# A change to a kernel

A Trainium2 kernel in raw Bass. Each change is traced through the code before it is run; then its result is given, and at the end why.

## The inputs

From the reference program:

~~~python
kernel_name = 'mk_gnn_ffn_d4_gnn_r32_4947c1'
~~~

The reference program's inputs, by name, type and shape:

~~~text
x: float32 [3125, 256]
src: int32 [50000]
dst: int32 [50000]
edge_weight: float32 [50000]
node_vec: float32 [3125]
L0_gnn_W: float32 [256, 256]
L0_ffn_gate_w: float32 [256, 8]
L0_ffn_gate_b: float32 [8]
L0_ffn_w1: float32 [8, 256, 1024]
L0_ffn_b1: float32 [8, 1024]
L0_ffn_w2: float32 [8, 1024, 256]
L0_ffn_b2: float32 [8, 256]
L1_gnn_W: float32 [3, 256, 256]
L1_gnn_b: float32 [3, 256]
L1_ffn_Wr: float32 [256, 8]
L1_ffn_W1s: float32 [256, 1024]
L1_ffn_b1s: float32 [1024]
L1_ffn_W2s: float32 [1024, 256]
L1_ffn_b2s: float32 [256]
L1_ffn_W1p: float32 [8, 256, 1024]
L1_ffn_b1p: float32 [8, 1024]
L1_ffn_W2p: float32 [8, 1024, 256]
L1_ffn_b2p: float32 [8, 256]
L2_gnn_W: float32 [256, 256]
L2_gnn_b: float32 [256]
L2_gnn_gamma: float32 [256]
L2_gnn_beta: float32 [256]
L2_ffn_router_w1: float32 [256, 128]
L2_ffn_router_b1: float32 [128]
L2_ffn_router_w2: float32 [128, 6]
L2_ffn_router_b2: float32 [6]
L2_ffn_expert_w1: float32 [6, 256, 256]
L2_ffn_expert_b1: float32 [6, 256]
L2_ffn_expert_w2: float32 [6, 256, 256]
L2_ffn_expert_b2: float32 [6, 256]
L2_ffn_expert_w3: float32 [6, 256, 256]
L2_ffn_expert_b3: float32 [6, 256]
L3_gnn_gat_w: float32 [256, 256]
L3_gnn_gat_a_src: float32 [4, 64]
L3_gnn_gat_a_tgt: float32 [4, 64]
L3_gnn_gat_b: float32 [256]
L3_gnn_ln_local_g: float32 [256]
L3_gnn_ln_local_b: float32 [256]
L3_gnn_ln_global_g: float32 [256]
L3_gnn_ln_global_b: float32 [256]
L3_gnn_ln2_g: float32 [256]
L3_gnn_ln2_b: float32 [256]
L3_gnn_in_proj_w: float32 [512, 256]
L3_gnn_conv_w: float32 [256, 4]
L3_gnn_conv_b: float32 [256]
L3_gnn_x_proj_w: float32 [48, 256]
L3_gnn_dt_proj_w: float32 [256, 16]
L3_gnn_dt_proj_b: float32 [256]
L3_gnn_A_log: float32 [256, 16]
L3_gnn_D_param: float32 [256]
L3_gnn_out_proj_w: float32 [256, 256]
L3_gnn_wl: float32 [256, 256]
L3_gnn_wg: float32 [256, 256]
L3_gnn_ff1_w: float32 [512, 256]
L3_gnn_ff1_b: float32 [512]
L3_gnn_ff2_w: float32 [256, 512]
L3_gnn_ff2_b: float32 [256]
L3_ffn_W1: float32 [256, 1024]
L3_ffn_b1: float32 [1024]
L3_ffn_Wg: float32 [1024, 8]
L3_ffn_bg: float32 [8]
L3_ffn_Wd: float32 [8, 1024, 256]
L3_ffn_bd: float32 [8, 256]
~~~

## The kernel

This version passes the check below. Parts that the changes do not touch are left out, as marked.

~~~python
from contextlib import ExitStack
import concourse.bass as bass
from concourse import mybir
ALU = mybir.AluOpType
ACT = mybir.ActivationFunctionType
F32 = mybir.dt.float32
BF16 = mybir.dt.bfloat16
I32 = mybir.dt.int32
U32 = mybir.dt.uint32
U16 = mybir.dt.uint16
F16 = mybir.dt.float16
F32R = mybir.dt.float32r
AX_X = mybir.AxisListType.X
RMAX = bass.bass_isa.ReduceOp.max
P = 128
N_NODES = 3125
D = 256
KD = D // P
NT = (N_NODES + P - 1) // P
NP = NT * P
LAST = N_NODES - (NT - 1) * P
G = 5
NG = NT // G
# ... lines 24 to 26 left out
RING = 16
HALF = RING // 2
ST = (SLOT_TILES + RING - 1) // RING * RING
SP_ = ST + RING
# ... lines 31 to 34 left out
HEADS, STATES, TAPS, RANK = 4, 16, 4, 16
CH = 400
NCH = NP // CH
TC = 640
NTC = NP // TC
STEP = RING // 2
STEPS = ST // STEP
ROW = D + HEADS
DEAD = NP - 1
PARTS = 3
ds, ts = bass.ds, bass.ts
# ... lines 46 to 61 left out
    def sb(self, name, shape, dt=F32):
        return self.ctx.enter_context(self.nc.sbuf_tensor(f"{self.name}_{name}", shape, dt))
# ... lines 64 to 71 left out
class RowDma:
    values = {}
    def __init__(self, nc, j, each):
        self.sem = nc.row_dma[j]
        self.start = self.values.get(j, 0)
        self.values[j] = self.start + each
    def wait(self, eng, count):
        eng.wait_ge(self.sem, self.start + count)
class Chain:
    def __init__(self, eng, sem):
        self.eng, self.sem, self.n = eng, sem, 0
    def __call__(self, ins):
        self.n += 1
        ins.then_inc(self.sem, 1)
# ... lines 86 to 90 left out
COLUMNS = 4
SCATTERED = 240
def load_constants(nc, k, edges):
    with Phase(nc, "init") as ph:
# ... lines 95 to 97 left out
        with nc.Block() as b:
# ... lines 99 to 105 left out
            def _(v):
# ... lines 107 to 116 left out
                v.tensor_scalar(k.lastmask[:, :], k.pnum[:, :], float(LAST), None, ALU.is_lt).then_inc(dv, 1)
# ... lines 118 to 139 left out
class SecondList:
    def __init__(self, nc, k, lists, rec):
        self.nc, self.k, self.lists, self.rec, self.issued = nc, k, lists, rec, 0
    def begin(self, ph, columns):
        first = self.issued
        self.columns = range(first, first + columns)
        self.counts = [sum(c // HALF % 2 == h for c in range(columns)) for h in range(2)]
        self.placed = [RowDma(self.nc, RING + h, 16 * self.counts[h]) for h in range(2)]
        self.onward = ph.sem("sl_onward")
        self.issued += columns
        self.sent = 0
    def fill(self, g, ph):
        gi, kl, _, _ = self.lists
        empty, cleared = ph.sb("sl_empty", [P, ST, 2], I32), ph.sem("sl_cleared")
        self.filled = RowDma(self.nc, 3, 16)
        g.memset(gi[:, ST:SP_], 0)
        g.memset(kl[:, ST:SP_], -1.0)
        g.memset(empty[:, :, 0], DEAD).then_inc(cleared, 1)
        g.memset(empty[:, :, 1].bitcast(F32), -1.0).then_inc(cleared, 1)
        g.wait_ge(cleared, 2)
        g.dma_start(self.rec.rearrange("(p t) w -> p (t w)", p=P), empty[:, :, :].rearrange("p t w -> p (t w)")).then_inc(self.filled.sem, 16)
        self.filled.wait(g, 16)
    def scatter(self, g, columns):
        k = self.k
        for n in range(self.sent, self.sent + columns):
            h, c = n // HALF % 2, self.columns[n]
            if n % HALF == 0 and n >= RING:
                self.placed[h].wait(g, 16 * HALF * (n // RING))
# ... lines 168 to 170 left out
    def finish(self, g):
        for placed, n in zip(self.placed, self.counts):
            placed.wait(g, 16 * n)
    def collect(self, g, ph):
        gi, kl, _, _ = self.lists
        got, back = ph.sb("sl_got", [P, ST, 2], I32), RowDma(self.nc, 3, 16)
# ... lines 177 to 180 left out
def sort_edges(nc, k, x, keys, wt, ns, by_src, by_dst, rec, vrow_dram, table, eps=1e-5):
    with Phase(nc, "es") as ph:
        xld, filled, back, vst = ph.sems("xld", 2, "hardware"), ph.sem("filled", "hardware"), ph.sem("back", "hardware"), ph.sem("vst", "hardware")
        stored = ph.sems("stored", G, "hardware")
        columns = [sum(c // HALF % 2 == h for c in range(SCATTERED)) for h in range(2)]
        placed, passed = [RowDma(nc, RING + h, 16 * columns[h]) for h in range(2)], ph.sem("passed")
        prepared, copied, dve, slots, split_keys = (ph.sem(n) for n in ("prepared", "copied", "dve", "slots", "split"))
        hot, ranked, counts, offsets, weighed, summed, marked, owned = (ph.sems(n, 2) for n in ("hot", "ranked", "counts", "offsets", "weighed", "summed", "marked", "owned"))
        oh_ready, used, hi_ready, lo_ready, away, drawn, moved_on = (ph.sem(n) for n in ("oh", "used", "hi", "lo", "away", "drawn", "onward"))
        valued, vturned, measured, rooted, root, rowed = (ph.sem(n) for n in ("valued", "vturned", "stats", "rooted", "root", "rowed"))
        C = EC - SCATTERED
# ... lines 192 to 216 left out
        with nc.Block() as b:
            @b.sync
            def _(sp):
                sp.dma_start(k.x[0:LAST, NT - 1, :], x[(NT - 1) * P:N_NODES, :]).then_inc(xld[1], 16)
                sp.wait_ge(prepared, 3)
                sp.dma_start(rec.rearrange("(p t) w -> p (t w)", p=P), empty[:, :, :].rearrange("p t w -> p (t w)")).then_inc(filled, 16)
                sp.dma_start(k.x[:, 0:NT - 1, :], x[0:(NT - 1) * P, :].rearrange("(t p) d -> p t d", p=P)).then_inc(xld[0], 16)
                for t in range(NT):
                    sp.wait_ge(rowed, t + 1)
                    sp.dma_start(table[ts(t, P), :], stage[:, t % G, :]).then_inc(stored[t % G], 16)
# ... lines 227 to 236 left out
            def _(g):
# ... lines 238 to 247 left out
                g.wait_ge(filled, 16)
                g.wait_ge(slots, 1)
                for c in range(SCATTERED):
                    if c % HALF == 0 and c >= RING:
                        placed[c // HALF % 2].wait(g, 16 * HALF * (c // RING))
# ... lines 253 to 255 left out
            def _(v):
# ... lines 257 to 264 left out
                def rank_step(q, j):
                    if j < NT:
                        v.tensor_scalar(oh[:, j, :], hi[:, q, :], k.iota[0:EP, j:j + 1], None, ALU.is_equal).then_inc(hot[q], 1)
# ... lines 268 to 270 left out
                def count(q):
# ... lines 272 to 274 left out
                    v.sem_inc(counts[q], 1)
# ... lines 276 to 301 left out
                def high_hots(n):
# ... lines 303 to 305 left out
                    v.tensor_tensor(ohhi[:, ts(n % HIGH, CHUNK), :], k.iota[0:EP, 0:NT].unsqueeze(1).broadcast_to([EP, CHUNK, NT]),
                                    spread(hi[:, n * CHUNK // EC, cols], NT), ALU.is_equal).then_inc(hi_ready, 1)
                def column(i):
                    at, col = i % COLUMNS, SCATTERED + i
# ... lines 310 to 313 left out
                    v.tensor_scalar(ohw[:, at, :], k.iota[0:EP, 0:P], lane[:, col:col + 1], wt[:, col:col + 1], ALU.is_equal, ALU.mult).then_inc(oh_ready, 1)
# ... lines 315 to 327 left out
                v.sem_inc(slots, 1)
# ... lines 329 to 342 left out
                for i in range(2, C):
# ... lines 344 to 384 left out
                    elif NORM0 < i <= NORM0 + NT:
# ... lines 386 to 388 left out
                        v.tensor_scalar(stage[:, t % G, :], k.x[:, t, :], mean[:, t:t + 1], rstd[:, t:t + 1], ALU.subtract, ALU.mult).then_inc(rowed, 1)
# ... lines 390 to 444 left out
            def _(pe):
                def offset(q):
                    pe.wait_ge(counts[q], 1)
# ... lines 448 to 454 left out
                def own(q):
# ... lines 456 to 465 left out
                def column(i):
# ... lines 467 to 486 left out
class NodeRanks:
# ... lines 488 to 494 left out
    def prepare(self, v):
        k = self.k
        v.memset(self.upto[:, 0:1], 0.0)
        v.tensor_tensor(self.earlier[:, :], k.ones[:, :], k.before[:, :], ALU.subtract).then_inc(self.ready, 1)
        v.wait_ge(self.ready, 1)
        v.tensor_tensor(self.earlier[:, :], self.earlier[:, :], k.ident[:, :], ALU.subtract).then_inc(self.ready, 1)
# ... lines 501 to 518 left out
def normalise(nc, name, k, scale=None, table=None, keep=False, dest=None, eps=1e-5, spill=None):
    with Phase(nc, name) as ph:
# ... lines 521 to 527 left out
        with nc.Block() as b:
            @b.vector
            def _(v):
# ... lines 531 to 547 left out
                with v.Fori(0, NG) as i:
                    for j in range(G):
# ... lines 550 to 554 left out
                        if dest is not None or table is not None:
                            v.tensor_scalar(stage[:, j, :], k.x[:, ds(t, 1), :].rearrange("p a d -> p (a d)"), mean[:, ds(t, 1)], rstd[:, ds(t, 1)],
                                            ALU.subtract, ALU.mult).then_inc(ready, 1)
# ... lines 558 to 561 left out
            def _(a):
                a.wait_ge(dve, NT + 7)
                a.activation(rstd[:, :], var[:, :], ACT.Sqrt).then_inc(root, 1)
                if dest is not None:
                    with a.Fori(0, NG) as i:
                        for j in range(G):
                            a.wait_ge(tdone[j], i + 1)
                            a.copy(dest[:, :, ds((i * G + j) * P, P)], pt[:, j, 0:D].rearrange("p (k n) -> p k n", k=KD)).then_inc(evac[j], 1)
# ... lines 570 to 593 left out
def load_tiles(eng, registers, own, first):
    eng.load(registers, own[0:1, ds(first, len(registers))])
    return [eng.snap(r, min_val=0, max_val=NT - 1) for r in registers]
class Tally:
    ROWS = 3
    GROUPS = 2 * (ST // RING) * ROWS
    WIDE = 4 * P
    BANKS = (NP + WIDE - 1) // WIDE
    BLANK = ST
    RING = 3
    EXACT = 4096
    MOST = 16
    SPARE = 64
    SHOWN = SPARE + MOST
# ... lines 608 to 614 stand in the diff
    MOST, SPARE, SHOWN = Tally.MOST, Tally.SPARE, Tally.SHOWN
    iters = ST // RING
    PAIRS = tuple((j, j + 1) for j in range(0, HALF, 2))
    TURN = ROWS * BANKS
    STEPS_BEFORE = tuple(TURN * (c + 1) // len(PAIRS) for c in range(len(PAIRS)))
    AHEAD = ((1, (0, 1, 2)),), ((2, (0, 1)),), ((2, (2,)), (3, (0,))), ((3, (1, 2)),)
    LAG = 2
    with Phase(nc, "at") as ph:
        staged, landed, passed = ph.sem("staged"), ph.row_dmas(RING, 16 * iters), ph.sem("passed")
        oh_ready, summed, added = ph.sem("oh"), ph.sem("summed"), ph.sem("added")
        chain, drawn, cleared, hot, counted, taken, numbered, stepped = (ph.sem(n) for n in ("chain", "drawn", "cleared", "hot", "counted", "taken", "numbered", "stepped"))
        stored, zeroed, crowded, ranked = ph.sems("stored", R, "hardware"), ph.sem("zeroed", "hardware"), ph.sem("crowded"), ph.sem("ranked")
        ix, near_by = ph.sb("ix", [P, RING], U32), ph.sb("near_by", [P, 2, RING])
        rows, oh = ph.sb("rows", [P, RING, D]), ph.sb("oh", [P, RING, P])
        heavy, order, lanes = ph.sb("heavy", [P, NT]), ph.sb("order", [P, NT]), ph.sb("lanes", [P, 1])
        which, prod, found = ph.sb("which", [P, NT, MOST]), ph.sb("prod", [P, NT, MOST]), ph.sb("found", [P, 3, SHOWN])
        ids, diag, base = ph.sb("ids", [P, 3, NT]), ph.sb("diag", [NT, NT]), ph.sb("base", [P, 2])
        number, near = ph.sb("number", [P, LEFT], I32), ph.sb("near", [P, LEFT], F16)
        part = ph.sb("part", [P, SP_], I32)
        right, left, none = (ph.sb(n, [P, SP_]) for n in ("right", "left", "none"))
        place, begun, slot = (ph.sb(n, [NT, SLOTS]) for n in ("place", "begun", "slot"))
        groups_i, groups, first, end, shift, final = (ph.sb(n, [NT, 1], I32 if n == "groups_i" else F32) for n in ("groups_i", "groups", "first", "end", "shift", "final"))
        column = ph.sb("column", [1, SLOTS], I32)
        ohr, ohl = ph.sb("ohr", [P, ROWS, ROWS, WIDE], BF16), ph.sb("ohl", [P, ROWS, ROWS, LEFT], BF16)
        new = k.y_raw[:, 0:ROWS * NP // 2].bitcast(U16).rearrange("p (u n) -> p u n", u=ROWS)
        snap = ph.sb("snap", [P, R, NP], U16)
        pc = ph.ps("pc", [P, BANKS + 1, 512])
        pm, sums = pc[:, BANKS, 0:P], (pc[:, BANKS, 0:D], pc[:, BANKS, D:2 * D])
        begin, spans = k.span[:, 0:1], k.span[:, 1:2]
        with nc.Block() as b:
            @b.gpsimd
            def _(g):
                g.iota(number[:, :], pattern=[[1, LEFT]], base=0, channel_multiplier=0).then_inc(numbered, 1)
                with g.Fori(0, iters) as i:
                    for j in range(RING):
                        if j % HALF == 0:
                            g.wait_ge(staged, 6 * i + 3 * (j // HALF) + 3)
                            g.sem_inc(passed, 1)
                        g.indirect_dma_start(rows[:, j, :], None, table,
                                             bass.IndirectOffsetOnAxis(ap=ix[:, j:j + 1], axis=0)).then_inc(landed[j].sem, 16)
                        if j % HALF == HALF - 1:
# ... lines 656 to 661 stand in the diff
                sp.dma_start(counts[GROUPS * P:(GROUPS + 1) * P, :], snap[:, R - 1, :]).then_inc(zeroed, 16)
                with sp.Fori(0, GROUPS // R) as i:
                    for u in range(R):
                        n = i * R + u
                        sp.wait_ge(stepped, n + ROWS + 1)
                        sp.sem_inc(passed, 1)
                        sp.dma_start(counts[ds(n * P, P), :], snap[:, u, :]).then_inc(stored[u], 16)
                for u in range(R):
                    sp.wait_ge(stored[u], 16 * (GROUPS // R))
            @b.vector
            def _(v):
                c = Chain(v, chain)
                v.tensor_copy(ix[:, :], gi[:, 0:RING]).then_inc(staged, 1)
                v.tensor_copy(near_by[:, 0, :], kl[:, 0:RING]).then_inc(staged, 1)
                v.tensor_copy(near_by[:, 1, :], wl[:, 0:RING]).then_inc(staged, 4)
                v.memset(snap[:, R - 1, :], 0).then_inc(stepped, ROWS)
                c(v.tensor_scalar(groups[:, :], spans, float(ROWS - 1), 683.0, ALU.add, ALU.mult))
# ... lines 679 to 715 left out
                v.memset(acc[:, :, :].rearrange("p k n -> p (k n)"), 0.0).then_inc(added, LAG)
# ... lines 717 to 721 left out
                def hots(n, u, columns, which_rows):
                    v.wait_ge(counted, BANKS * n + BANKS)
                    for j in which_rows:
                        v.tensor_scalar(ohr[:, u, j, :], near[:, 0:WIDE], right[:, ds(columns[j], 1)], None, ALU.is_equal).then_inc(hot, 1)
                        v.tensor_scalar(ohl[:, u, j, :], near[:, :], left[:, ds(columns[j], 1)], None, ALU.is_equal).then_inc(hot, 1)
                def add(i, h, pair):
                    first = i * RING + h * HALF + pair[0]
                    for j, tile in zip(pair, load_tiles(v, tile_numbers, own, first)):
                        v.wait_ge(summed, first + len(pair))
                        v.wait_ge(added, i * RING + h * HALF + j + LAG)
                        v.tensor_tensor(acc[:, :, ts(tile, P)], acc[:, :, ts(tile, P)],
                                        sums[j % 2].rearrange("p (k n) -> p k n", k=KD), ALU.add).then_inc(added, 1)
                def step(r, u, again=True):
                    m = r * ROWS + u
                    v.wait_ge(taken, BANKS * m + 2 * BANKS)
# ... lines 737 to 741 left out
                    v.tensor_tensor(snap[:, u, :], snap[:, (u - 1) % R, :], new[:, u, :], ALU.add).then_inc(stepped, 1)
                def half(i, h, start=0, end=False):
# ... lines 744 to 757 left out
                    now, later = slice(h * HALF, (h + 1) * HALF), ds(i * RING + RING + h * HALF, HALF)
                    v.tensor_copy(ix[:, now], gi[:, later]).then_inc(staged, 1)
                    v.tensor_copy(near_by[:, 0, now], kl[:, later]).then_inc(staged, 1)
                    v.tensor_copy(near_by[:, 1, now], wl[:, later]).then_inc(staged, 1)
# ... lines 762 to 795 left out
            def _(a):
                a.sem_inc(taken, BANKS)
                with a.Fori(0, GROUPS // ROWS) as i:
                    for u in range(ROWS):
# ... lines 800 to 802 left out
                        for q in range(BANKS):
                            w = Tally.width(q)
                            a.wait_ge(counted, BANKS * n + ROWS * BANKS + q + 1)
                            a.copy(new[:, u, q * WIDE:q * WIDE + w], pc[:, q, 0:w]).then_inc(taken, 1)
            @b.tensor
            def _(pe):
                pe.sem_inc(counted, ROWS * BANKS)
# ... lines 810 to 817 left out
                def count(n, u, q):
                    w = Tally.width(q)
                    pe.wait_ge(taken, BANKS * n + q + 1)
# ... lines 821 to 825 left out
                def add_up(i, h, pair):
                    for j in pair:
# ... lines 828 to 830 left out
                        pe.wait_ge(added, i * RING + h * HALF + pair[0] + LAG)
# ... lines 832 to 834 left out
                with pe.Fori(0, iters) as i:
                    for h in range(2):
                        step = 0
                        for c, pair in enumerate(PAIRS):
                            while step < STEPS_BEFORE[c]:
                                s, q = divmod(step, BANKS)
# ... lines 841 to 843 left out
                pe.wait_ge(crowded, 2)
                pe.matmul(pm[:, 16:16 + NT], k.ones[0:NT, :], diag[:, :], start=True, stop=True).then_inc(ranked, 1)
                pe.wait_ge(crowded, 3)
                for q in range(3):
# ... lines 848 to 859 stand in the diff
        met, kept, spread_out = RowDma(nc, 0, 16 * LAYERS), RowDma(nc, 1, 16 * NT * (LAYERS - 1)), RowDma(nc, 2, 48 if first else 16)
        xld = None if first else ph.sems("xld", len(parts), "hardware")
        diffed, looped, multiplied, summed, taken, transformed, freed, scaled, passed = (
            ph.sem(n) for n in ("diffed", "looped", "multiplied", "summed", "taken", "transformed", "freed", "scaled", "passed"))
        upper, halved, chain = (ph.sem(n) for n in ("upper", "halved", "chain"))
        cu, diff, tmp = ph.sb("cu", [P, R, W], U16), ph.sb("diff", [P, DIFFS, W], F32R), ph.sb("tmp", [P, 2, D])
        high, low = ph.sb("high", [P, NT, D], F32R), ph.sb("low", [P, NT, D], F32R)
        if not first:
            corr = ph.sb("corr", [SHOWN, NP], F16)
# ... lines 869 to 882 stand in the diff
                    yield n, s, n * NT + s
        with nc.Block() as b:
            @b.sync
# ... lines 886 to 899 stand in the diff
                    g.indirect_dma_start(k.y[0:SHOWN, NT - 1, :], None, table, bass.IndirectOffsetOnAxis(ap=k.heavy[:, 0:1], axis=0)).then_inc(met.sem, 16)
# ... lines 901 to 909 stand in the diff
                    g.dma_start(corr[SPARE:SHOWN, :], excess).then_inc(spread_out.sem, 16)
                    for n in range(1, len(parts) + 1):
                        g.wait_ge(xld[n - 1], 16)
                    g.indirect_dma_start(k.y[0:SHOWN, NT - 1, :], None, table, bass.IndirectOffsetOnAxis(ap=k.heavy[:, 0:1], axis=0)).then_inc(met.sem, 16)
                    second.scatter(g, columns[0])
                for l in range(1, LAYERS):
# ... lines 916 to 919 left out
                    g.indirect_dma_start(k.y[0:SHOWN, NT - 1, :], None, table, bass.IndirectOffsetOnAxis(ap=k.heavy[:, 0:1], axis=0)).then_inc(met.sem, 16)
                    second.scatter(g, columns[l])
                second.finish(g)
                if not first:
                    second.collect(g, ph)
            @b.scalar
            def _(a):
# ... lines 927 to 929 left out
                for i, l in enumerate(turned):
                    _, w, bias = layers[l]
                    a.dma_start(wsb[:, i, :, :], w.rearrange("(k p) n -> p k n", p=P)).then_inc(wld, 16)
                    a.dma_start(bb[:, i, :], bias.partition_broadcast(P)).then_inc(wld, 16)
                def split(l, s):
# ... lines 935 to 941 stand in the diff
                    a.copy(high[:, s, :], k.y[:, s, :]).then_inc(upper, 1)
# ... lines 943 to 963 stand in the diff
                v.sem_inc(diffed, R)
                def output(i, l, t):
                    w = turned.index(l)
                    v.wait_ge(transformed, i + 1)
# ... lines 968 to 973 left out
                    v.scalar_tensor_tensor(tmp[:, i % 2, :], rows, k.dinv[:, t:t + 1], bb[:, w, :], ALU.mult, ALU.add).then_inc(freed, 1)
                    v.wait_ge(freed, i + 1)
                    v.tensor_scalar(k.y[:, t, :], tmp[:, i % 2, :], 0.0, k.dinv[:, t:t + 1], ALU.max, ALU.mult).then_inc(scaled, 1)
                def halve(l, s):
# ... lines 978 to 984 stand in the diff
                        v.tensor_copy(column[:, :], column_i[:, :]).then_inc(chain, 1)
# ... lines 986 to 1044 stand in the diff
            @b.tensor
            def _(pe):
                def transform(n, j):
                    for i, l, t in outputs(n)[j:j + 1]:
                        pe.wait_ge(taken, BANKS * (n + 1))
                        if i == 0:
                            pe.wait_ge(wld, 32 * len(turned))
                        if i >= 4:
                            pe.wait_ge(freed, i - 3)
                        for q in range(KD):
# ... lines 1055 to 1065 stand in the diff
                        moving = diff[rows, m % DIFFS, ts(q % 2, H)]
                        pe.matmul(pa[:, q, 0:H], high[rows, s, ts(q // 2, P)], moving, start=s == 0, stop=False)
                        mm = pe.matmul(pa[:, q, 0:H], low[rows, s, ts(q // 2, P)], moving, start=False, stop=s == NT - 1)
# ... lines 1069 to 1077 stand in the diff
    return ap.unsqueeze(2).broadcast_to([ap.shape[0], ap.shape[1], n])
HOT = 8
def block_count(pairs, experts, size=BLOCK):
    n = (pairs + experts * (size - 1)) // size
    return n + n % 2
def logits(nc, name, k, hidden, w, bias, E, lg, act=None, w_in=None, b_in=None):
    C = NP // NG
    H = C // 2
    FT = hidden // P
    MB = min(4, 2 * FT)
    with Phase(nc, name) as ph:
# ... lines 1089 to 1100 left out
        with nc.Block() as b:
# ... lines 1102 to 1135 left out
            def _(a):
                a.sem_inc(mid_act, MB)
                a.wait_ge(ld, 16 * n_ld)
                with a.Fori(0, NG) as i:
                    if w_in is not None:
                        for h in range(2):
                            for f in range(FT):
                                a.wait_ge(mid, (2 * i + h) * FT + f + 1)
                                a.activation(hs[:, h, f, :], pm[:, (h * FT + f) % MB, 0:H], act, bias=bin_[:, f:f + 1]).then_inc(mid_act, 1)
                    a.wait_ge(mul, i + 1)
                    dst = lst[:, :].rearrange("e (h n) -> e h n", h=2)
                    if bias is not None:
                        a.activation(dst, pl[0:E, :, 0:H], ACT.Identity, bias=bsb[:, 0:1]).then_inc(evac, 1)
                    else:
                        a.copy(dst, pl[0:E, :, 0:H]).then_inc(evac, 1)
# ... lines 1151 to 1169 left out
class SharedExpert:
    HALF = G * P // 2
# ... lines 1172 to 1177 left out
        self.ph, self.py = ph.ps("sh_ph", [P, 2, 512]), ph.ps("sh_py", [P, 2, 512])
# ... lines 1179 to 1228 left out
def route(nc, name, k, lg, E, kind, nblocks, share=None, size=BLOCK, values=None, second=None, columns=0):
    C = {"capacity": 1, "top1": 1, "shared": 2, "soft2": 2}[kind]
# ... lines 1231 to 1239 left out
        before, tot, incl = (ph.sb(n, [P, N, EE]) for n in ("before", "tot", "incl"))
# ... lines 1241 to 1393 left out
def expert_blocks(nc, name, k, table, ybuf, nblocks, hidden, last, size=BLOCK, rank=False):
# ... lines 1395 to 1402 left out
    own = hidden[0][0].shape[0] > 1
    n_ld = 2 + 2 * (len(per) - own)
    common = [q for q, (w, _, _) in enumerate(hidden) if w.shape[0] == 1]
    with Phase(nc, name) as ph:
# ... lines 1407 to 1420 left out
        pt, phid, py = ph.ps("pt", [P, 2, 512]), ph.ps("phid", [P, NB, 512]), ph.ps("py", [P, 2, 512])
        ranks = NodeRanks(ph, k) if rank else None
        iters = nblocks // 2
        with nc.Block() as b:
# ... lines 1425 to 1442 left out
            def _(pe):
# ... lines 1444 to 1453 left out
                def block(i, s, more):
# ... lines 1455 to 1490 left out
            def _(a):
# ... lines 1492 to 1497 left out
                def block(i, s, more):
# ... lines 1499 to 1518 left out
            def _(v):
                v.sem_inc(ydone, 2)
                def outputs(i, s):
                    stored[s].wait(v, 16 * i)
                    v.wait_ge(loaded[s], 16 * n_ld * i + 16 * n_ld)
                    for n in range(NR):
                        v.wait_ge(ymul, (i * 2 + s) * NR + n + 1)
                        v.tensor_tensor(ys[:, s, n, :], py[:, (s * NR + n) % 2, 0:D], bls[:, s, :], ALU.add).then_inc(ydone, 1)
# ... lines 1527 to 1559 left out
    def __init__(self, acc, w, bias=None):
        self.acc, self.w, self.bias = acc, w, bias
# ... lines 1562 to 1598 left out
class Gathered:
    RING = 16
# ... lines 1601 to 1606 left out
        self.rows = ph.sb("rows", [P, self.RING, self.choices, D])
# ... lines 1608 to 1627 left out
def refresh(nc, name, k, source, scale=None, table=None, keep=False, dest=None, gate=None, spill=None, eps=1e-5):
    TB, SLOTS = 3, 2 * G
    with Phase(nc, name) as ph:
# ... lines 1631 to 1654 left out
        with nc.Block() as b:
# ... lines 1656 to 1726 left out
            def _(a):
# ... lines 1728 to 1731 left out
                def turned(g):
# ... lines 1733 to 1792 left out
def batch_norm(nc, k, gamma, beta, eps=1e-5):
    with Phase(nc, "bn") as ph:
# ... lines 1795 to 1799 left out
        with nc.Block() as b:
# ... lines 1801 to 1825 left out
            def _(v):
# ... lines 1827 to 1841 left out
                with v.Fori(0, NG) as i:
                    at = n + i * G * 3
# ... lines 1844 to 1862 left out
def affine_norm(nc, name, k, src, gain, bias, dest, eps=1e-5):
    with Phase(nc, name) as ph:
# ... lines 1865 to 1868 left out
        with nc.Block() as b:
# ... lines 1870 to 1874 left out
            def _(v):
# ... lines 1876 to 1892 left out
                with v.Fori(0, NG) as i:
                    rows = [dest[:, ds(i * G + j, 1), :].rearrange("p a d -> p (a d)") for j in range(G)]
                    at = n + i * G * m
# ... lines 1896 to 1939 left out
def join_paths(nc, k, w, lists, zs, kept, ys, refill, t2):
    F, own, ZR, RG, SLOTS = D // HEADS, lists[3], 3, 10, 4
    groups = [slice(g * G, g * G + G) for g in range(NG)]
    pairs = [range(t, min(t + 2, NT)) for t in range(0, NT, 2)]
    rows, held = k.rows, k.x
    with Phase(nc, "jp") as ph:
        zld, yld, stored = ph.sems("zld", ZR, "hardware"), ph.sems("yld", NG, "hardware"), ph.sems("stored", G, "hardware")
        wld, vld, refilled = ph.sem("wld", "hardware"), ph.sem("vld", "hardware"), ph.sem("refilled", "hardware")
        begun, risen, powered, told, chain, scaled = (ph.sem(n) for n in ("begun", "risen", "powered", "told", "chain", "scaled"))
# ... lines 1949 to 1960 left out
        with nc.Block() as b:
            @b.sync
            def _(sp):
# ... lines 1964 to 1970 left out
                ends = [max(c - ZR + 1, 0) * CH // P for c in range(NCH)]
# ... lines 1972 to 2221 left out
class GraphAttention:
# ... lines 2223 to 2225 left out
        self.k, self.table, self.kl_rows, self.ag = k, table, kl_rows, ag
        self.gi, self.kl, _, self.own = lists
        self.landed = ph.row_dmas(2, 16 * STEP * (STEPS // 2))
        self.near = ph.sems("at_near", 2, "hardware")
        self.picked, self.hot, self.turned_hot, self.looked, self.joined, self.topped = (ph.sem("at_" + n) for n in ("picked", "hot", "turned_hot", "looked", "joined", "topped"))
        self.turned, self.risen, self.told, self.held, self.powered, self.fallen = (ph.sem("at_" + n) for n in ("turned", "risen", "told", "held", "powered", "fallen"))
        self.weighed, self.summed, self.added, self.chain, self.passed, self.asked, self.went = (ph.sem("at_" + n) for n in ("weighed", "summed", "added", "chain", "passed", "asked", "went"))
        self.ix = ph.sb("at_ix", [P, 2, STEP], U32)
        self.rows, self.oh = ph.sb("at_rows", [P, RING, ROW]), ph.sb("at_oh", [P, RING, P])
# ... lines 2235 to 2238 left out
        self.pa, self.gl, self.pm = ph.ps("at_pa", [P, 2, 512]), ph.ps("at_gl", [P, 2, 256]), ph.ps("at_pm", [P, 512])
# ... lines 2240 to 2267 left out
    def scores(self, v, d, h):
        s = 2 * d + h
        n = self.prepared + s * self.CHAINED
        slots = self.rows[:, h * STEP:(h + 1) * STEP, D:ROW]
# ... lines 2272 to 2291 left out
    def add(self, v, d, h, tiles, which=range(STEP)):
# ... lines 2293 to 2341 left out
    def products(self, pe, d, h, which=range(STEP)):
# ... lines 2343 to 2358 left out
    def weigh(self, a, d, h, which=range(STEP)):
        a.wait_ge(self.powered, 2 * d + h + 3)
        F = D // HEADS
        for j in (h * STEP + n for n in which):
            for q in range(HEADS):
                part = self.rows[:, j, q * F:(q + 1) * F]
                ins = a.activation(part, part, ACT.Identity, scale=self.rows[:, j, D + q:D + q + 1])
            ins.then_inc(self.weighed, 1)
def project_heads(nc, k, w, heads, lists, table, xs, kl_rows):
    W = D + 2 * HEADS
    kl = lists[1]
    with Phase(nc, "tg") as ph:
        ld, mul, ready, done, passed = ph.sem("ld", "hardware"), ph.sem("mul"), ph.sem("ready"), ph.sem("done"), ph.sem("passed")
        stored, spilled, dve, turned, cast = ph.sems("stored", G, "hardware"), ph.sem("spilled", "hardware"), ph.sem("dve"), ph.sem("turned"), ph.sem("cast")
# ... lines 2373 to 2438 left out
def mamba_and_attention(nc, k, w, lists, kl_rows, drams):
    xs, zs, bc, table, y_kept = drams
    R = RANK + 2 * STATES
# ... lines 2442 to 2446 left out
    with Phase(nc, "mx") as ph:
# ... lines 2448 to 2470 left out
        neg, grown, multiplied, scanned, outed, summed, carried, closed, flushed, passed, passed_pe = (
# ... lines 2472 to 2474 left out
        with nc.Block() as b:
# ... lines 2476 to 2747 left out
            def _(v):
                ga.prepare(v)
                v.sem_inc(xput, 2)
                v.sem_inc(multiplied, 2 * KD)
# ... lines 2752 to 2854 left out
                def multiply(pair, c, s):
                    for o in range(KD):
                        v.wait_ge(b_landed[s], 16 * pair + 16)
                        v.wait_ge(summed, (pair * 2 + s) * KD + o + 1)
                        v.tensor_tensor(dbx[:, s, o, :], xc[:, o, ds(c * TC, TC)], bb[:, s, :], ALU.mult).then_inc(multiplied, 1)
                def scan(pair, state, s):
                    for o in range(KD):
                        n = (pair * 2 + s) * KD + o
                        v.wait_ge(grown, n + 1)
                        v.wait_ge(multiplied, n + 1 + 2 * KD)
                        v.wait_ge(carried, n + 1)
                        v.tensor_tensor_scan(da[:, s, o, :], da[:, s, o, :], dbx[:, s, o, :], last[:, o, ds(state, 1)], ALU.mult, ALU.add).then_inc(scanned, 1)
                def outputs(pair, s):
                    for o in range(KD):
                        v.wait_ge(scanned, (pair * 2 + s) * KD + o + 1)
                        v.wait_ge(c_landed[s], 16 * pair + 16)
                        v.tensor_tensor(dbx[:, s, o, :], da[:, s, o, :], cb[:, s, :], ALU.mult).then_inc(outed, 1)
# ... lines 2872 to 2899 left out
    xs, ys, zs, bc, table, kl_rows, x_kept, y_kept = drams
# ... lines 2901 to 2903 left out
        def sb(name, shape, dt=F32):
            return ctx.enter_context(nc.sbuf_tensor(name, shape, dt))
# ... lines 2906 to 2910 left out
            with nc.sbuf_tensor("rows", [P, NT, D], F32) as k.rows:
# ... lines 2912 to 2918 left out
def program(nc, a, out):
    k = Keep()
    with ExitStack() as ctx:
        def sb(name, shape, dt=F32):
            return ctx.enter_context(nc.sbuf_tensor(name, shape, dt))
# ... lines 2924 to 2930 left out
        k.ident, k.before, k.ones, k.onesmask = (sb(n, [P, P]) for n in ("ident", "before", "ones", "onesmask"))
# ... lines 2932 to 2934 left out
        by_src = (sb("s_gi", [P, SP_], U32), sb("s_kl", [P, SP_]), sb("s_wl", [P, SP_]), sb("s_own", [1, SP_], I32))
# ... lines 2936 to 2939 left out
        k.edge_to, k.edge_rec = sb("edge_to", [EP, EC], U32), sb("edge_rec", [EP, EC, 2], I32)
        k.span, k.final = sb("span", [NT, 2]), sb("final", [1, NT], I32)
        k.heavy, k.heavy_node = sb("heavy", [Tally.SHOWN, 3], U32), sb("heavy_node", [Tally.SHOWN, 1])
        k.block_expert = sb("block_expert", [1, MAX_BLOCKS], I32)
        ybuf = dram("ybuf", (MAX_BLOCKS * BLOCK, D))
        RowDma.values.clear()
        nc.row_dma = [ctx.enter_context(nc.semaphore(f"row_dma{j}", n)) for j, n in enumerate(ROW_DMAS)]
        table = dram("table", (NP, D))
        rec = dram("rec", (P * ST, REC), I32)
        xs, ys, heads = dram("xs", (NP, D)), dram("ys", (NP, D)), dram("heads", (NP, ROW))
        x_kept, y_kept, kl_rows = dram("x_kept", (P, NT, D)), dram("y_kept", (P, NT, D)), dram("kl_rows", (SP_ * P,), BF16)
        counts, excess = dram("counts", ((Tally.GROUPS + 1) * P, NP), U16), dram("excess", (Tally.MOST, NP), F16)
        zs, bc, vrow = dram("zs", (P, KD, NP)), dram("bc", (2 * STATES, NP)), dram("vrow", (NP,))
        def edges(v):
            return v.rearrange("(p c) -> p c", c=EC)
# ... lines 2955 to 2962 stand in the diff
        refresh(nc, "c1", k, Gathered(ybuf[0:16 * BLOCK, :], 1), scale=k.dinv, table=table, keep=True)
        dense_layers(nc, "a2", k, counts, excess, table, [("next", a["L1_gnn_W"][0], a["L1_gnn_b"][0]), ("next", a["L1_gnn_W"][1], a["L1_gnn_b"][1]), ("sums", None, None)], second, (80, 80, 80))
        refresh(nc, "t22", k, Transformed(k.t, a["L1_gnn_W"][2], a["L1_gnn_b"][2]), table=table, keep=True, dest=k.t, gate=(a["L1_ffn_Wr"], None, 8, k.lg[:, :, 0:8]))
        nb = block_count(2 * N_NODES, 8)
        route(nc, "r3", k, k.lg[:, :, 0:8], 8, "shared", nb, share=[a["L1_ffn_" + n][8] for n in ("W1", "b1", "W2", "b2")], second=second, columns=85)
        expert_blocks(nc, "e3", k, table, ybuf, nb, [(a["L1_ffn_W1"], a["L1_ffn_b1"], ACT.Gelu)], (a["L1_ffn_W2"], a["L1_ffn_b2"]))
        refresh(nc, "c3", k, Gathered(ybuf[0:nb * BLOCK, :], 2), scale=k.dinv, table=table)
        dense_layers(nc, "a4", k, counts, excess, table, [("keep", a["L2_gnn_WT"], a["L2_gnn_b"])], second, (EC - second.issued,), first=False)
# ... lines 2971 to 3023 left out
~~~

## The check

Each version is built for the chip and then run in the instruction-level simulator with its race detector on. The run must end, and the outputs must be finite and agree with the reference within bounds. A version can fail by a data race, a semaphore race, a deadlock, NaN or inf, wrong values, a read of memory that it has not written, or a refusal by the build. The simulator fills memory that was never written with NaN and refuses most reads of bytes that still belong to an earlier tile.

## Change 1, to the kernel above

~~~diff
--- before.py
+++ after.py
@@ -608,7 +608,7 @@
     @classmethod
     def width(cls, a):
         return min(cls.WIDE, NP - a * cls.WIDE)
-def sum_and_count(nc, k, lists, table, acc, counts):
+def sum_and_count(nc, k, lists, table, acc, counts, second):
     gi, kl, wl, own = lists
     ROWS, GROUPS, WIDE, BANKS, R = Tally.ROWS, Tally.GROUPS, Tally.WIDE, Tally.BANKS, Tally.RING
     SLOTS, LEFT = GROUPS * ROWS, BANKS * P
@@ -656,6 +656,7 @@
                             for m in range(j + 1 - HALF, j + 1):
                                 g.tensor_scalar(oh[:, m, :], k.iota[:, 0:P], near_by[:, 0, m:m + 1], near_by[:, 1, m:m + 1],
                                                 ALU.is_equal, ALU.mult).then_inc(oh_ready, 1)
+                second.fill(g, ph)
             @b.sync
             def _(sp):
                 sp.wait_ge(stepped, ROWS)
@@ -848,12 +849,13 @@
                     mm = pe.matmul(pm[0:SHOWN, 64 + q:65 + q], found[:, q, :], k.ones[:, 0:1], start=True, stop=True)
                 mm.then_inc(ranked, 1)
 def dense_layers(nc, name, k, counts, excess, table, layers, second, columns, first=True):
-    W, R, DIFFS, EARLY, LATE, BEHIND = NP // NG, 5, 4, 3, 8, 10
-    H, TILES, BANKS = W // 2, G, 2 * KD
+    SPANS = ((0, 7), (7, 13), (13, 19), (19, NT))
+    W, R, DIFFS, EARLY, LATE, BEHIND = 7 * P, 5, 3, 3, 8, 10
+    TURNS, BANKS, FIRST_LEFT = len(SPANS), 2 * KD, SPANS[-1][0]
     MOST, SPARE, SHOWN = Tally.MOST, Tally.SPARE, Tally.SHOWN
     parts = ((0, 1), (1, 5), (5, 15), (15, NT))
     LAYERS = len(layers)
-    PASSES = LAYERS * NG
+    PASSES = LAYERS * TURNS
     turned = [l for l, (mode, _, _) in enumerate(layers) if mode != "sums"]
     with Phase(nc, name) as ph:
         near, wld = ph.sems("near", R, "hardware"), ph.sem("wld", "hardware")
@@ -869,14 +871,19 @@
         else:
             ends = ph.sb("ends", [SHOWN, 2, NP], U16)
             corr = ends[:, 0, :].bitcast(F16)
-            column_i, column = ph.sb("column_i", [SHOWN, W], I32), ph.sb("column", [SHOWN, W])
+            column = ph.sb("column", [SHOWN, W])
             whole, own, near_by = ph.sb("whole", [SHOWN, W]), ph.sb("own", [SHOWN, W]), ph.sb("near_by", [SHOWN, W], F32R)
+            column_i = whole[:, :].bitcast(I32)
         second.begin(ph, sum(columns))
         wsb, bb = ph.sb("w", [P, len(turned), KD, D]), ph.sb("bb", [P, len(turned), D])
         pa, pz = ph.ps("pa", [P, BANKS, 512]), ph.ps("pz", [P, 4, 512])
         def outputs(n):
-            l, p = divmod(n, NG)
-            return [(turned.index(l) * NT + p * TILES + j, l, p * TILES + j) for j in range(TILES)] if l in turned else []
+            l, p = divmod(n, TURNS)
+            return [(turned.index(l) * NT + t, l, t) for t in range(*SPANS[p])] if l in turned else []
+        def columns_of(p):
+            return slice(SPANS[p][0] * P, SPANS[p][1] * P)
+        def width(p):
+            return (SPANS[p][1] - SPANS[p][0]) * P
         def steps():
             for n in range(PASSES):
                 for s in range(NT):
@@ -886,14 +893,14 @@
             def _(sp):
                 numbers = [sp.alloc_register(f"{name}_final{j}") for j in range(R)]
                 with sp.Fori(0, LAYERS) as l:
-                    with sp.Fori(0, NG) as p:
+                    for p in range(TURNS):
                         for s in range(NT):
                             if s % R == 0:
                                 sp.load(numbers, k.final[0:1, s:s + R])
                                 slots = [sp.snap(r, min_val=0, max_val=Tally.GROUPS - 1) for r in numbers]
-                            sp.wait_ge(diffed, (l * NG + p) * NT + s + 2)
+                            sp.wait_ge(diffed, (l * TURNS + p) * NT + s + 2)
                             sp.sem_inc(passed, 1)
-                            sp.dma_start(cu[:, s % R, :], counts[ds(slots[s % R] * P, P), ds(p * W, W)]).then_inc(near[s % R], 16)
+                            sp.dma_start(cu[:, s % R, 0:width(p)], counts[ds(slots[s % R] * P, P), columns_of(p)]).then_inc(near[s % R], 16)
             @b.gpsimd
             def _(g):
                 if first:
@@ -901,9 +908,8 @@
                     for q in range(2):
                         g.indirect_dma_start(ends[:, q, :], None, counts, bass.IndirectOffsetOnAxis(ap=k.heavy[:, 1 + q:2 + q], axis=0)).then_inc(spread_out.sem, 16)
                     g.iota(column_i[:, :], pattern=[[1, W]], base=0, channel_multiplier=0).then_inc(chain, 1)
-                    second.fill(g, ph)
                     second.scatter(g, columns[0])
-                    g.wait_ge(chain, 2 + 6 * NG)
+                    g.wait_ge(chain, 2 + 6 * TURNS)
                     g.dma_start(excess, corr[SPARE:SHOWN, :]).then_inc(spread_out.sem, 16)
                     spread_out.wait(g, 48)
                 else:
@@ -935,7 +941,7 @@
                     if l == 0 and not first and s in [t for t, _ in parts]:
                         a.wait_ge(xld[[t for t, _ in parts].index(s)], 16)
                     if l:
-                        a.wait_ge(multiplied, NT * (l * NG - 1) + s + 1)
+                        a.wait_ge(multiplied, NT * (l * TURNS - 1) + s + 1)
                         a.wait_ge(scaled, (l - 1) * NT + s + 1)
                     if s == NT - 1:
                         met.wait(a, 16 * (l + 1))
@@ -943,21 +949,22 @@
                 for s in range(NT):
                     split(0, s)
                 for n in range(PASSES):
-                    l, p = divmod(n, NG)
+                    l, p = divmod(n, TURNS)
                     if l and p == 0:
-                        for s in range(NT - TILES, NT):
+                        for s in range(FIRST_LEFT, NT):
                             split(l, s)
-                    if l + 1 < LAYERS and p == NG - 1:
-                        for s in range(NT - TILES):
+                    if l + 1 < LAYERS and p == TURNS - 1:
+                        for s in range(FIRST_LEFT):
                             split(l + 1, s)
                     if l:
-                        a.wait_ge(transformed, outputs(n - NG)[-1][0] + 1)
+                        a.wait_ge(transformed, outputs(n - TURNS)[-1][0] + 1)
+                    at, H = SPANS[p][0] * P, width(p) // 2
                     for q in range(BANKS):
                         if q < BANKS - 1:
                             a.wait_ge(summed, n * (BANKS - 1) + q + 1)
                         else:
                             a.wait_ge(multiplied, NT * (n + 1))
-                        a.copy(k.t[:, q // 2, p * W + q % 2 * H:p * W + (q % 2 + 1) * H], pa[:, q, 0:H]).then_inc(taken, 1)
+                        a.copy(k.t[:, q // 2, at + q % 2 * H:at + (q % 2 + 1) * H], pa[:, q, 0:H]).then_inc(taken, 1)
                 a.wait_ge(wld, 32 * len(turned))
             @b.vector
             def _(v):
@@ -978,7 +985,7 @@
                     v.wait_ge(upper, l * NT + s + 1)
                     v.tensor_tensor(low[:, s, :], k.y[:, s, :], high[:, s, :].bitcast(F32), ALU.subtract).then_inc(halved, 1)
                 def exceed(p, q):
-                    rows, now = slice(SPARE, SHOWN), slice(p * W, (p + 1) * W)
+                    rows, now, w = slice(SPARE, SHOWN), columns_of(p), width(p)
                     if p == 0 and q == 0:
                         v.wait_ge(chain, 1)
                         spread_out.wait(v, 32)
@@ -986,59 +993,60 @@
                     at = 2 + 6 * p
                     v.wait_ge(chain, at + q)
                     if q == 0:
-                        v.tensor_tensor(whole[rows, :], ends[rows, 0, now], ends[rows, 1, now], ALU.subtract).then_inc(chain, 1)
+                        v.tensor_tensor(whole[rows, 0:w], ends[rows, 0, now], ends[rows, 1, now], ALU.subtract).then_inc(chain, 1)
                     elif q == 1:
-                        v.tensor_scalar(own[rows, :], column[rows, :], float(p * W), k.heavy_node[rows, 0:1], ALU.add, ALU.is_equal).then_inc(chain, 1)
+                        v.tensor_scalar(own[rows, 0:w], column[rows, 0:w], float(SPANS[p][0] * P), k.heavy_node[rows, 0:1], ALU.add, ALU.is_equal).then_inc(chain, 1)
                     elif q == 2:
-                        v.tensor_copy(near_by[rows, :], whole[rows, :]).then_inc(chain, 1)
+                        v.tensor_copy(near_by[rows, 0:w], whole[rows, 0:w]).then_inc(chain, 1)
                     elif q == 3:
-                        v.tensor_tensor(near_by[rows, :], near_by[rows, :].bitcast(F32), own[rows, :], ALU.add).then_inc(chain, 1)
+                        v.tensor_tensor(near_by[rows, 0:w], near_by[rows, 0:w].bitcast(F32), own[rows, 0:w], ALU.add).then_inc(chain, 1)
                     elif q == 4:
-                        v.tensor_tensor(whole[rows, :], whole[rows, :], near_by[rows, :].bitcast(F32), ALU.subtract).then_inc(chain, 1)
+                        v.tensor_tensor(whole[rows, 0:w], whole[rows, 0:w], near_by[rows, 0:w].bitcast(F32), ALU.subtract).then_inc(chain, 1)
                     else:
-                        v.tensor_tensor(corr[rows, now], whole[rows, :], own[rows, :], ALU.add).then_inc(chain, 1)
+                        v.tensor_tensor(corr[rows, now], whole[rows, 0:w], own[rows, 0:w], ALU.add).then_inc(chain, 1)
                 v.wait_ge(wld, 32 * len(turned))
                 loops = 0
                 for n, s, m in steps():
-                    l, p = divmod(n, NG)
+                    l, p = divmod(n, TURNS)
                     rows = slice(0, P if s < NT - 1 else SPARE)
                     v.wait_ge(near[s % R], 16 * (m // R + 1))
                     if m >= DIFFS:
                         v.wait_ge(multiplied, m - DIFFS + 1)
-                    own_tile = s // TILES == p
+                    w, own_tile = width(p), SPANS[p][0] <= s < SPANS[p][1]
                     if first and l == 0 and NT - BEHIND <= s < NT - BEHIND + 6:
                         exceed(p, s - NT + BEHIND)
                     if s == NT - 1:
                         if first:
-                            v.wait_ge(chain, 8 + 6 * min(n, NG - 1))
+                            v.wait_ge(chain, 8 + 6 * min(n, TURNS - 1))
                         else:
                             spread_out.wait(v, 16)
-                        v.tensor_copy(diff[SPARE:SHOWN, m % DIFFS, :], corr[SPARE:SHOWN, p * W:(p + 1) * W]).then_inc(looped, 1)
+                        v.tensor_copy(diff[SPARE:SHOWN, m % DIFFS, 0:w], corr[SPARE:SHOWN, columns_of(p)]).then_inc(looped, 1)
                         loops += 1
                         v.wait_ge(looped, loops)
                     if s:
-                        ins = v.tensor_tensor(diff[rows, m % DIFFS, :], cu[rows, s % R, :], cu[rows, (s - 1) % R, :], ALU.subtract)
+                        ins = v.tensor_tensor(diff[rows, m % DIFFS, 0:w], cu[rows, s % R, 0:w], cu[rows, (s - 1) % R, 0:w], ALU.subtract)
                     else:
-                        ins = v.tensor_copy(diff[:, m % DIFFS, :], cu[:, 0, :])
+                        ins = v.tensor_copy(diff[:, m % DIFFS, 0:w], cu[:, 0, 0:w])
                     ins.then_inc(looped if own_tile else diffed, 1)
                     if own_tile:
                         loops += 1
-                        block = diff[rows, m % DIFFS, ts(s % TILES, P)]
+                        block = diff[rows, m % DIFFS, ts(s - SPANS[p][0], P)]
                         v.wait_ge(looped, loops)
                         v.tensor_tensor(block, block.bitcast(F32), k.ident[rows, :], ALU.add).then_inc(diffed, 1)
-                    if n and LATE <= s < LATE + TILES:
+                    if n and LATE <= s:
                         for o in outputs(n - 1)[s - LATE:s - LATE + 1]:
                             output(*o)
                     if l == 0 and p == 0:
                         halve(0, s)
-                    if l + 1 < LAYERS and p == NG - 1 and s >= BEHIND:
+                    if l + 1 < LAYERS and p == TURNS - 1 and s >= BEHIND:
                         halve(l + 1, s - BEHIND)
                     if l and p == 0:
-                        if s < TILES:
-                            halve(l, NT - BEHIND + s)
-                        elif NT - BEHIND <= s < NT - BEHIND + TILES - 1:
-                            halve(l, s + TILES)
-                        elif s == NT - TILES + 1:
+                        left = NT - BEHIND
+                        if left + s < FIRST_LEFT:
+                            halve(l, left + s)
+                        elif left <= s and FIRST_LEFT + s - left < NT - 1:
+                            halve(l, FIRST_LEFT + s - left)
+                        elif s == NT - 4:
                             halve(l, NT - 1)
                 for o in outputs(PASSES - 1):
                     output(*o)
@@ -1055,11 +1063,11 @@
                             mm = pe.matmul(pz[:, i % 4, 0:D], k.t[:, q, ts(t, P)], wsb[:, turned.index(l), q, :], start=q == 0, stop=q == KD - 1)
                         mm.then_inc(transformed, 1)
                 for n, s, m in steps():
-                    l, p = divmod(n, NG)
+                    l, p = divmod(n, TURNS)
                     if p == 0:
                         pe.wait_ge(halved, l * NT + s + 1)
                     pe.wait_ge(diffed, m + 1 + R)
-                    rows = slice(0, P if s < NT - 1 else SHOWN)
+                    rows, H = slice(0, P if s < NT - 1 else SHOWN), width(p) // 2
                     for q in range(BANKS):
                         if n and s == 0:
                             pe.wait_ge(taken, BANKS * (n - 1) + q + 1)
@@ -1069,9 +1077,9 @@
                         if s == NT - 1 and q < BANKS - 1:
                             mm.then_inc(summed, 1)
                     mm.then_inc(multiplied, 1)
-                    if n and EARLY <= s < EARLY + TILES:
+                    if n and EARLY <= s:
                         transform(n - 1, s - EARLY)
-                for j in range(TILES):
+                for j in range(len(outputs(PASSES - 1))):
                     transform(PASSES - 1, j)
 BLOCK = 2 * P
 def spread(ap, n):
@@ -2955,8 +2963,8 @@
         with nc.sbuf_tensor("src", [EP, EC], I32) as src, nc.sbuf_tensor("dst", [EP, EC], I32) as dst, nc.sbuf_tensor("wt", [EP, EC], F32) as wt, nc.sbuf_tensor("ns", [P, NT], F32) as ns:
             load_constants(nc, k, ((src, edges(a["src"])), (dst, edges(a["dst"])), (wt, edges(a["edge_weight"])), (ns, a["node_vec"])))
             sort_edges(nc, k, a["x"], (src, dst), wt, ns, by_src, by_dst, rec, vrow, table)
-        sum_and_count(nc, k, by_src, table, k.t, counts)
         second = SecondList(nc, k, by_dst, dram("rec_dst", (P * ST, 2), I32))
+        sum_and_count(nc, k, by_src, table, k.t, counts, second)
         refresh(nc, "t0", k, Transformed(k.t, a["L0_gnn_WT"]), table=table, keep=True, dest=k.t, gate=(a["L0_ffn_gate_w"], a["L0_ffn_gate_b"], 8, k.lg[:, :, 0:8]))
         route(nc, "r1", k, k.lg[:, :, 0:8], 8, "capacity", 16, values=vrow)
         expert_blocks(nc, "e1", k, table, ybuf, 16, [(a["L0_ffn_w1"], a["L0_ffn_b1"], ACT.Relu)], (a["L0_ffn_w2"], a["L0_ffn_b2"]), rank=True)
~~~

### Trace

1. The hunks in order.
- `sum_and_count` takes `second`, and its gpsimd stream calls `second.fill(g, ph)` after the loop. This touches `sl_empty`, `sl_cleared`, `rec_dst`, the tails of `by_dst`, and `nc.row_dma[3]`.
- `dense_layers` replaces five 640-column passes with four `SPANS` of 7, 6, 6 and 6 tiles. `W` becomes 896 and `DIFFS` 3. `column_i` becomes a view of `whole`.
- The sync stream unrolls `p`, and its loads use `width(p)` and `columns_of(p)`.
- The gpsimd stream drops `fill`, and its chain total uses `TURNS`.
- The scalar splits and copies use `FIRST_LEFT`, `at` and a per-pass `H`.
- The vector stream changes `exceed`, the diffs, the outputs and the `halve` schedule.
- The tensor stream changes `H` and the transform range.
- The program builds `second` before `sum_and_count`.

2. PSUM widths. `H` is 448 for span 0 and 384 for the others. Both fit a 512-column fp32 bank. `ts(1, 384)` reads 384:768 of `diff`, inside the part written by `0:w` with w = 768. The copies land at `at + 384`, inside the span, and the spans tile 0 to 3200.

3. Does the `diff` ring of three get overwritten early? Step m waits `multiplied >= m - 2`. The buffer's last reader is step m-3, whose completion gives that count. At m = 3 the wait is 1, and at m = 99 it is 97. Closed by `v.wait_ge(multiplied, m - DIFFS + 1)`.

4. `cu` ring. `diffed` starts at 5. The load for m overwrites the slot of m-5, last read by diff m-4, after which `diffed` is (m-3)+5 = m+2. The wait `(l * TURNS + p) * NT + s + 2` equals m+2. At l=1, p=0, s=0 it is 102, and m is 100. Only one load per `near` semaphore is outstanding, since diff m-5 waited for the previous one.

5. Aliased `column_i`. gpsimd's iota fills all 80x896 elements of `whole` as I32 and raises `chain` to 1. Vector waits for 1, copies into `column` and raises it to 2. The first write of `whole` then waits for `at + q` = 2. Pass 3 ends at 2+6*4 = 26, which is gpsimd's wait. The wait at s = 24 is 8+6n: 8, 14, 20, 26. Partition slices start at 64 as before, and the order is sound.

6. `halve` order for l >= 1. The previous layer's pass 3 does tiles 0 to 14 at s = 10 to 24. Pass 0 then does 15 to 18 at s = 0 to 3, 19 to 23 at s = 15 to 19, and 24 at s = 21. That is each tile once, in order. PE at step 19 needs tile 19, halved at vector step 15. At step 24 it needs tile 24, halved at 21, and vector reaches 21 with `multiplied` for step 18 only. No cycle arises there.

7. Do the splits hang? `split(l, 19..24)` needs `scaled` up to l*25. Those outputs run at s = 8 to 13 of pass 0, before `halve(l, 19)` at s = 15. `split(l+1, 0..18)` in pass 3 needs outputs up to tile 18, also done at s = 8 to 13. The transforms they need wait for copies of the preceding pass, which the scalar stream issued in its preceding iteration. Transform j = 6 runs at s = 9 and output j = 6 at s = 14; later slices are empty. With `LAYERS` = 1 the final `outputs(3)` has six entries and `range(len(...))` covers them.

8. Space in `dense_layers`, first form: `cu` +2560, `diff` +512, and the five small tiles of 2560 become four of 3584, +1536. `sl_empty` leaves, 8*ST bytes. `SLOT_TILES`, from which `ST` is computed, and some of the global allocations are in omitted lines, so no total can be formed. In the other form growth is 3072, but it holds one NP-wide F16 row set where the first form has `ends` plus four working tiles.

9. The moved `fill`: its bytes. It memsets only the tails `ST:SP_` of `by_dst` and its own `sl_empty`, and waits `cleared` at 2 before the DMA. `filled.wait` holds gpsimd until the list has landed, so later scatters in `dense_layers` find it filled. The data side holds.

10. The moved `fill`: its semaphore. It makes `self.filled = RowDma(self.nc, 3, 16)`, hence `nc.row_dma[3]`. In `dense_layers` the neighbours were `RowDma(nc, 0, ...)`, `(nc, 1, ...)` and `(nc, 2, ...)`, so 3 was free. In `sum_and_count` there is `landed = ph.row_dmas(RING, 16 * iters)`, with the local `R` being the Tally ring and `RING` the module's 16. The body of `row_dmas` is left out. Its result has `.sem`, its second argument is `each`, and `SecondList` uses `RING + h` for its own two, which points to indices 0 to 15. So `landed[3].sem` is the same semaphore.

11. Values. Let S be the start of `landed[3]`. The gathers of column j = 3 raise it to S + 16*iters. `filled.start` is S + 16*iters, and `filled.wait` asks for 16 more. That wait is met only when both the gathers and the fill are complete. The other side is the reader of gathered rows: before using column 3 of the last trip, it needs S + 16*iters. (The printed lines omit that wait, lines 828 to 830, but `landed` exists for it.)

12. Is the last column-3 gather known to have landed before the fill DMA issues? gpsimd, last trip: `g.wait_ge(staged, 6*i + 3)`, gathers 0 to 7, eight `oh` builds, `g.wait_ge(staged, 6*i + 6)`, gathers 8 to 15, eight builds, then `fill`. The `staged` increments for the last trip's second half come from vector's preceding trip, `later = ds(i * RING + RING + h * HALF, HALF)`, so they do not depend on the last trip's sums. `fill` waits only for its own `cleared`. Nothing printed makes gpsimd wait for `landed[3]` or for the PE's use of it.

13. Consequence. Both DMAs can be in flight with one semaphore. The Trainium skill's DMA page says that two DMAs sharing a semaphore can let a wait pass before the earlier one has fully landed, because the later one's engine completions fill the count, and asks for one semaphore per in-flight slot. Sharing the gpsimd queue does not help, since completion is not FIFO. PE's wait for S + 16*iters can be met by part gather and part fill, and the fill's increment is unordered with that wait.

14. Could the other rings hide this? `SecondList.scatter` waits `placed[h]` before it starts the next batch of eight on that semaphore, and each sync load in step 4 follows the completion of the load before it on its `near` semaphore. The fill has no such wait on `landed[3]`.

15. Weighing. The dense rewrite closes at every count traced. The fault met first is in `sum_and_count`: semaphore `row_dma[3]` carries the last gather and the fill with no order between them. Missing lines for `row_dmas` and the PE wait leave some doubt, and register or space pressure is a smaller risk. The forecast is a semaphore race reported in the counting phase.

Verdict before the run: it fails with a semaphore race (chance of passing: 22 in 100).

### Result

The version failed with a semaphore race.

~~~text
SemaphoreRace: Pool (I-5065) increments semaphore 103:row_dma3 from 416 to 432 and is not ordered after PE (I-6956)'s wait for it >= 416, which can be met by Pool (I-5001) (incremented it to 416) and also by this update: on hardware the wait may pass after either.
~~~

## Trying a fix

Steps 10 to 13 found it: semaphore 103, `row_dma3`, is both `landed[3].sem` and `self.filled.sem`. Pool I-5001 is the gather reaching 416, I-5065 the moved fill's increment to 432, and PE I-6956 the wait for 416. The repair must put the fill after the counted gathers; a Pool wait for the full count supplies that.

~~~diff
--- before.py
+++ after.py
@@ -657,4 +657,5 @@
                                 g.tensor_scalar(oh[:, m, :], k.iota[:, 0:P], near_by[:, 0, m:m + 1], near_by[:, 1, m:m + 1],
                                                 ALU.is_equal, ALU.mult).then_inc(oh_ready, 1)
+                landed[3].wait(g, 16 * iters)
                 second.fill(g, ph)
             @b.sync
~~~

Pool reaches the fill only after `row_dma3` holds 416, so its increment to 432 follows every increment that PE's wait counted and cannot stand in for one. The gathers are already issued and depend on nothing later in Pool's stream, so the new wait should not deadlock. That `landed[3]` has `wait` is likely. The remaining risk is a second fault in the rewritten `dense_layers`, whose counts closed when traced. Chance of passing: 85 in 100.

The patched version passed the check.

The run confirms that `landed[3]` has a `wait` and that Pool reaches it without a deadlock; the patched version was not run on a chip. The patch cures the fault: the fill's increment now follows every increment that PE's wait counted. It gives up the overlap of the fill, its memsets included, with the last column-3 gather. The try's "must" was too strict: ordering the fill after PE's wait, or giving it a semaphore that no gather uses, would also remove this race. The rest of change 1 stays. The printed lines show no second place to mend.

## Why change 1 failed

For a wait for at least a count, a further increment is safe when it is ordered after the wait, or after the increments that the wait counted; it races when it is ordered after neither and can stand in for one that the wait counted. The message applies this rule. The kernel before change 1 also used index 3, but `fill` stood in `dense_layers`, a later phase than the gathers and PE's wait.

A run on a chip could give wrong values. The Trainium skill's DMA page says each of 16 engines posts its own +1, so early fill completions can complete the count while part of the gather is still missing. PE could then read stale rows (not run).

The trace in hindsight. The forecast was right. Steps 10 to 13 decided it, and the message fits step 11's arithmetic: S + 16*iters is 416 and the fill adds 16 to reach 432. Step 10 inferred the index mapping with the body of `row_dmas` left out, and step 11 assumed PE's wait from left-out lines; the message confirms both for column 3. The patched version keeps the dense rewrite, so the space doubt in step 8 and the hang questions in steps 6 and 7 are settled for the check.

To carry over. When a DMA with its own completion wait is moved into another phase, list every user of its semaphore index there, including rings made by a helper. For each wait for at least a count on that index that does not count the moved DMA's increment, check that this increment is ordered after that wait, or after all the increments that the wait counts. Otherwise order it so, or give the DMA a semaphore of its own.
